# A change to a kernel

A Trainium2 kernel in raw Bass. Each change is traced through the code before it is run; then its result is given, and at the end why.

## The kernel

This version passes the check below.

~~~python
from contextlib import ExitStack
import concourse.bass as bass
from concourse import mybir
F32 = mybir.dt.float32
F32R = mybir.dt.float32r
U16 = mybir.dt.uint16
ALU = mybir.AluOpType
ACT = mybir.ActivationFunctionType
AX_X = mybir.AxisListType.X
LEAST = -3.4028235e38
P = 128
CH = 32
SPT = P // CH
E = 8
def adaln_ffn_program(nc: bass.Bass, x, cond, wk, proj, b_row, lora_b, consts, out):
    TOK, D = x.shape
    TILES = TOK // P
    C = D // P
    B = TOK // CH
    K = wk.shape[0]
    HALF = (proj.shape[1] // C - P) // 2
    ER = lora_b.shape[0]
    R = ER // E
    BH, HH, EH = D // 2, ER // 2, E // 2
    assert HALF == BH + HH + EH and ER == P
    OG = P // CH
    NG = CH // OG
    EARLY = 8
    LAST = TILES - 1
    TRANSPOSE_AT, LORA_AT, LATE_LORA_AT = 12, 20, 14
    BY_DMA = range(EARLY, TILES - 4)
    SMALL = HALF - BH
    QUARTER = HALF // 2
    SIDE = QUARTER - SMALL
    BUFS = 3
    def out_buffer(t):
        return t % 2 if t < EARLY else (2, 0, 1)[(t - EARLY) % BUFS]
    def last_in_buffer(t):
        return max((u for u in range(t) if out_buffer(u) == out_buffer(t)), default=None)
    ctx = ExitStack()
    with ctx:
        def sb(name, shape, dt=F32):
            return ctx.enter_context(nc.sbuf_tensor(name, shape, dt))
        def sem(name):
            return ctx.enter_context(nc.semaphore(name))
        xs = sb("xs", [P, TILES + 1, D])
        mixm = sb("mixm", [P, TILES, P])
        y_hi = sb("y_hi", [P, 2, C, P], F32R)
        y_lo = sb("y_lo", [P, 2, C, P], F32R)
        proj_raw = sb("proj_raw", [P, C, 2 * HALF + P])
        proj_sum = sb("proj_sum", [P, 2, HALF])
        v0 = sb("v0", [P, 2, HALF])
        proj_hi = sb("proj_hi", [P, C, 2, HALF], F32R)
        proj_lo = sb("proj_lo", [P, C, 2, HALF], F32R)
        lb_raw = sb("lb_raw", [P, D])
        lb_hi = sb("lb_hi", [P, 2 * D], F32R)
        lb_lo = sb("lb_lo", [P, 2 * D], F32R)
        csum_all = sb("csum", [P, 2 * (HALF + SMALL)])
        ones = sb("ones", [P, P])
        warm_r = sb("warm_r", [P, 2 * P], F32R)
        ones8 = sb("ones8", [P, E])
        b_base = sb("b_base", [P, D])
        ab_row = sb("ab_row", [P, 2, D])
        warm = sb("warm", [P, 1])
        cond_sb = sb("cond_sb", [P, cond.shape[1]])
        const_sb = sb("const_sb", [P, consts.shape[1]])
        wk_sb = sb("wk_sb", [P, wk.shape[1]])
        h0 = sb("h0", [P, B])
        h1 = sb("h1", [P, B])
        lg = sb("lg", [B, K])
        nmx = sb("nmx", [B, 1])
        ex = sb("ex", [B, K])
        esum = sb("esum", [B, 1])
        rsum = sb("rsum", [B, 1])
        att = sb("att", [B, P])
        attT = sb("attT", [P, B])
        abias = sb("abias", [P, TILES, 1])
        zb = sb("zb", [P, TILES, E])
        tau = sb("tau", [P, 2])
        hb = sb("hb", [P, 2, ER])
        g = sb("g", [P, 2, ER])
        g_parts = sb("g_parts", [P, 2, 2, ER], U16)
        gT_parts = sb("gT_parts", [P, 2, 2, P], U16)
        gT = sb("gT", [P, 2, P])
        gT_hi = sb("gT_hi", [P, 2, P], F32R)
        gT_lo = sb("gT_lo", [P, 2, P], F32R)
        at = 0
        def columns(n, tile):
            nonlocal at
            at += n
            return tile[:, at - n:at]
        embT, w0, w1, w2, b2, b_router, b0, b1 = (columns(n, cond_sb) for n in (B, P, P, K, K, E, 1, 1))
        at = 0
        ident, inv_k = (columns(n, const_sb) for n in (P, E))
        ps_y_all = ctx.enter_context(nc.psum_tensor("ps_y", [P, 2, 512], F32))
        ps_o_all = ctx.enter_context(nc.psum_tensor("ps_o", [P, 2 * BUFS, 512], F32))
        ps_o_flat = ps_o_all[:, :, :].rearrange("p b n -> p (b n)")
        def ps_y(p):
            return ps_y_all[:, p, :].rearrange("p (c n) -> p c n", c=C)
        def ps_out(t):
            b = 2 * out_buffer(t)
            return ps_o_all[:, b:b + 2, :]
        def ps_half(t, h):
            return ps_out(t)[:, h, SMALL * (1 - h):SMALL * (1 - h) + HALF]
        def ps_base(t):
            return ps_out(t)[:, :, SMALL:HALF]
        def ps_small(t):
            b = 2 * out_buffer(t) * 512 + HALF
            return ps_o_flat[:, b:b + 2 * (512 - HALF)].rearrange("p (h n) -> p h n", h=2)[:, :, 0:SMALL]
        def ps_gT(t):
            return ps_out(t)[:, 1, HALF:HALF + P]
        csum_base = csum_all[:, :].rearrange("p (h n) -> p h n", h=2)[:, :, 0:BH]
        csum_small = csum_all[:, BH:BH + 2 * SMALL].rearrange("p (h n) -> p h n", h=2)
        def raw(c):
            return proj_raw[:, c, 0:2 * HALF].rearrange("p (h n) -> p h n", h=2)
        def route_scratch(bank, first):
            return [bank[:, first + n * E:first + (n + 1) * E] for n in range(5)]
        ps_mid_last, ps_outer_last = ps_out(LAST)[:, 0, 0:HALF], ps_out(LAST)[:, 1, 0:HALF]
        ps_small_last = ps_mid_last[:, SIDE:SIDE + 2 * SMALL].rearrange("p (h n) -> p h n", h=2)
        ps_mid_base = ps_out(LAST)[:, 0, 0:2 * (HALF - SIDE)].rearrange("p (h n) -> p h n", h=2)[:, :, 0:SIDE]
        ps_outer_base = ps_outer_last.rearrange("p (h n) -> p h n", h=2)
        ps_gT_last = ps_y_all[:, LAST % 2, 256:256 + P]
        ps_scratch_last = ps_out(LAST)[:, 0, :]
        def mid(row):
            return row[:, QUARTER:QUARTER + 2 * SIDE].rearrange("p (h n) -> p h n", h=2)
        def outer(row):
            return row[:, 0:2 * (D - QUARTER)].rearrange("p (h n) -> p h n", h=2)[:, :, 0:QUARTER]
        ps_h0, ps_h1, ps_lg = ps_y_all[:, 0, 0:B], ps_y_all[:, 1, 0:B], ps_y_all[:, 0, 128:128 + K]
        ps_attT, ps_abias = ps_y_all[:, 1, 128:128 + B], ps_o_all[:, 3, 384:384 + B]
        ps_warm = ps_o_all[:, 3, 0:2 * P]
        ps_csum = ps_o_all[:, 2:4, 0:HALF]
        ps_csum_base = ps_o_flat[:, 2 * 512:2 * 512 + 2 * (512 + SMALL)].rearrange("p (h n) -> p h n", h=2)[:, :, 0:BH]
        ps_csum_small = ps_o_flat[:, 2 * 512 + BH:3 * 512 + BH].rearrange("p (h n) -> p h n", h=2)[:, :, 0:SMALL]
        ps_agg = ps_o_all[:, 4:6, :].rearrange("p c (g b) -> p (c g) b", b=B)
        cond_in, wk_in, b_row_in, const_in, lb_in = (sem(n) for n in ("cond_in", "wk_in", "b_row_in", "const_in", "lb_in"))
        proj_in = [sem(f"proj_in{c}") for c in range(C)]
        x_in = [sem(f"x_in{t}") for t in range(TILES)]
        warm_set, warmed, stored, ones_set, ones8_set = (sem(n) for n in ("warm_set", "warmed", "stored", "ones_set", "ones8_set"))
        h0_mm, h0_done, h1_mm, h1_done, lg_mm = (sem(n) for n in ("h0_mm", "h0_done", "h1_mm", "h1_done", "lg_mm"))
        soft, exp_done, att_done = sem("soft"), sem("exp_done"), sem("att_done")
        att_mm, attT_done, abias_mm, abias_done = (sem(n) for n in ("att_mm", "attT_done", "abias_mm", "abias_done"))
        agg_mm, mixm_zeroed, mixm_act, mixm_dve = (sem(n) for n in ("agg_mm", "mixm_zeroed", "mixm_act", "mixm_dve"))
        proj_hi_done = [sem(f"proj_hi_done{c}") for c in range(C)]
        csum_mm, wk_zeroed, att_zeroed = sem("csum_mm"), sem("wk_zeroed"), sem("att_zeroed")
        csum_small_done, csum_base_done = sem("csum_small_done"), sem("csum_base_done")
        proj_added, proj_sum_done = sem("proj_added"), sem("proj_sum_done")
        v0_mm, v0_act, v0_dve = sem("v0_mm"), sem("v0_act"), sem("v0_dve")
        proj_lo_done = [sem(f"proj_lo_done{c}") for c in range(C)]
        lb_hi_done, lb_lo_done = sem("lb_hi_done"), sem("lb_lo_done")
        zb_part, zb_done = sem("zb_part"), sem("zb_done")
        x_ab_done, x_sum_done, ab_row_done = sem("x_ab_done"), sem("x_sum_done"), sem("ab_row_done")
        y_mm, y_hi_done, y_lo_done = sem("y_mm"), sem("y_hi_done"), sem("y_lo_done")
        proj_mm, g_done, gT_mm, gT_hi_done, gT_lo_done = (sem(n) for n in ("proj_mm", "g_done", "gT_mm", "gT_hi_done", "gT_lo_done"))
        parted, gT_in, joined = sem("parted"), sem("gT_in"), sem("joined")
        z_done, zs_done, cs_done, tau_done, wgt_done = (sem(n) for n in ("z_done", "zs_done", "cs_done", "tau_done", "wgt_done"))
        out_mm, out_done = sem("out_mm"), sem("out_done")
        half_mm, half_done = sem("half_mm"), sem("half_done")
        mid_mm, mid_done, outer_mm, outer_done = (sem(n) for n in ("mid_mm", "mid_done", "outer_mm", "outer_done"))
        x_t = x.rearrange("(t p) d -> t p d", p=P)
        out_t = out.rearrange("(t p) d -> t p d", p=P)
        block = ctx.enter_context(nc.Block())
        @block.sync
        def _(sp):
            def load(t):
                sp.dma_start(xs[:, t, :], x_t[t]).then_inc(x_in[t], 16)
            def store(t):
                sp.wait_ge(out_done, t + 1)
                sp.dma_start(out_t[t], xs[:, t, :]).then_inc(stored, 16)
            sp.dma_start(cond_sb[:, :], cond).then_inc(cond_in, 16)
            w = proj.shape[1] // C
            for c in range(C):
                sp.dma_start(proj_raw[:, c, :], proj[:, c * w:(c + 1) * w]).then_inc(proj_in[c], 16)
                if c == 0:
                    sp.dma_start(const_sb[:, :], consts).then_inc(const_in, 16)
                    sp.wait_ge(wk_zeroed, 1)
                    sp.dma_start(wk_sb[0:K, :], wk).then_inc(wk_in, 16)
            load(1)
            load(2)
            sp.dma_start(lb_raw[:, :], lora_b).then_inc(lb_in, 16)
            load(0)
            sp.dma_start(b_base[:, :], b_row.broadcast_to([P, D])).then_inc(b_row_in, 16)
            for t in range(3, TILES):
                load(t)
            for t in range(LAST - 1):
                store(t)
            xs_last = xs[:, LAST:TILES + 1, :].rearrange("p t d -> p (t d)")
            sp.wait_ge(mid_done, 1)
            sp.dma_start(mid(out_t[LAST]), mid(xs_last)).then_inc(stored, 16)
            sp.wait_ge(half_done, 1)
            sp.dma_start(out_t[LAST - 1][:, 0:BH], xs[:, LAST - 1, 0:BH]).then_inc(stored, 16)
            sp.wait_ge(stored, 16 * (TILES + 3))
        @block.gpsimd
        def _(pool):
            nc.gpsimd.memset(warm[:, :], 0.0).then_inc(warm_set, 1)
            nc.gpsimd.memset(ones[:, :], 1.0).then_inc(ones_set, 1)
            nc.gpsimd.memset(warm_r[:, :].bitcast(F32), 0.0).then_inc(ones_set, 1)
            nc.gpsimd.memset(ones8[:, :], 1.0).then_inc(ones8_set, 1)
            nc.gpsimd.memset(mixm[:, 0:EARLY, :], 0.0).then_inc(mixm_zeroed, 1)
            nc.gpsimd.memset(mixm[:, EARLY:TILES, :], 0.0).then_inc(mixm_zeroed, 1)
            def residual(t):
                if t == 0:
                    pool.wait_ge(x_in[0], 16)
                else:
                    pool.wait_ge(y_mm, t)
                pool.wait_ge(ab_row_done, t + 1)
                nc.gpsimd.tensor_tensor(xs[:, t, :], xs[:, t, :], ab_row[:, t % 2, :], ALU.add).then_inc(x_ab_done, 1)
                pool.wait_ge(b_row_in, 16)
                pool.wait_ge(x_ab_done, t + 1)
                nc.gpsimd.tensor_tensor(xs[:, t, :], xs[:, t, :], b_base[:, :], ALU.add).then_inc(x_sum_done, 1)
            def lo_proj(c):
                pool.wait_ge(proj_hi_done[c], 1)
                nc.gpsimd.tensor_tensor(proj_lo[:, c, :, :], raw(c), proj_hi[:, c, :, :].bitcast(F32),
                                        ALU.subtract).then_inc(proj_lo_done[c], 1)
            pool.wait_ge(proj_in[0], 16)
            pool.wait_ge(proj_in[1], 16)
            nc.gpsimd.tensor_tensor(proj_sum[:, :, :], raw(0), raw(1), ALU.add).then_inc(proj_added, 1)
            for c in range(2, C):
                pool.wait_ge(proj_in[c], 16)
                pool.wait_ge(proj_added, c - 1)
                nc.gpsimd.tensor_tensor(proj_sum[:, :, :], proj_sum[:, :, :], raw(c),
                                        ALU.add).then_inc(proj_added if c < C - 1 else proj_sum_done, 1)
            lo_proj(2)
            pool.wait_ge(abias_done, SPT)
            pool.wait_ge(csum_small_done, 1)
            pool.wait_ge(cond_in, 16)
            for h in range(2):
                zh = zb[:, :, EH * h:EH * h + EH]
                nc.gpsimd.tensor_tensor(zh, abias[:, :, :].broadcast_to([P, TILES, EH]),
                                        csum_small[:, h, HH:SMALL].unsqueeze(1).broadcast_to([P, TILES, EH]),
                                        ALU.mult).then_inc(zb_part, 1)
            pool.wait_ge(zb_part, 2)
            nc.gpsimd.tensor_tensor(zb[:, :, :], zb[:, :, :], b_router.unsqueeze(1).broadcast_to([P, TILES, E]),
                                    ALU.add).then_inc(zb_done, 1)
            for t in range(TILES):
                residual(t)
        @block.scalar
        def _(act):
            def hi_y(t):
                act.wait_ge(y_mm, t)
                nc.scalar.copy(y_hi[:, t % 2, :, :], ps_y(t % 2)).then_inc(y_hi_done, 1)
            def hi_proj(c):
                act.wait_ge(proj_in[c], 16)
                nc.scalar.copy(proj_hi[:, c, :, :], raw(c)).then_inc(proj_hi_done[c], 1)
            def scale_csum(t):
                if t >= 2:
                    act.wait_ge(x_ab_done, t - 1)
                nc.scalar.activation(ab_row[:, t % 2, :].rearrange("p (h n) -> p h n", h=2), csum_base,
                                     ACT.Copy, scale=abias[:, t, :]).then_inc(ab_row_done, 1)
            def hi_gT(t, ps, count):
                act.wait_ge(gT_mm, count if t < EARLY else count - len(BY_DMA))
                nc.scalar.copy(gT_hi[:, t % 2, :], ps).then_inc(gT_hi_done, 1)
            def part_g(t):
                p, n = t % 2, t - BY_DMA[0] + 1
                act.wait_ge(g_done, t + 1)
                nc.scalar.copy(g_parts[:, p, :, :], g[:, p, :].bitcast(U16).rearrange("p (n h) -> p h n", h=2)).then_inc(parted, 1)
                act.wait_ge(parted, n)
                act.dma_start_transpose(gT_parts[:, p, :, :], g_parts[:, p, :, :].rearrange("p h n -> p (h n)")).then_inc(gT_in, 16)
            def join_g(t):
                p, n = t % 2, t - BY_DMA[0] + 1
                act.wait_ge(gT_in, 16 * n)
                nc.scalar.copy(gT[:, p, :].bitcast(U16).rearrange("p (n h) -> p h n", h=2), gT_parts[:, p, :, :]).then_inc(joined, 1)
                act.wait_ge(joined, n)
                nc.scalar.copy(gT_hi[:, p, :], gT[:, p, :]).then_inc(gT_hi_done, 1)
            def lay_out_mix(tiles, pairs):
                for j, s in pairs:
                    q = slice(CH * s, CH * s + CH)
                    cp = nc.scalar.copy(mixm[q, tiles, q].rearrange("p t (g j) -> p j t g", j=OG)[:, j],
                                        ps_agg[CH * j:CH * j + CH].rearrange("p g (t s) -> p s t g", s=SPT)[:, s, tiles])
                return cp
            act.wait_ge(warm_set, 1)
            nc.scalar.activation(warm[:, :], warm[:, :], ACT.Gelu).then_inc(warmed, 1)
            act.wait_ge(cond_in, 16)
            act.wait_ge(h0_mm, 1)
            nc.scalar.activation(h0[:, :], ps_h0, ACT.Gelu, bias=b0).then_inc(h0_done, 1)
            act.wait_ge(h1_mm, 1)
            nc.scalar.activation(h1[:, :], ps_h1, ACT.Gelu, bias=b1).then_inc(h1_done, 1)
            act.wait_ge(warmed, 1)
            nc.scalar.activation(warm[:, :], warm[:, :], ACT.Exp).then_inc(warmed, 1)
            act.wait_ge(soft, 2)
            nc.scalar.activation(ex[:, :], lg[:, :], ACT.Exp, bias=nmx[:, :],
                                 accum_out=esum[:, :]).then_inc(exp_done, 1)
            for c in range(1, C):
                hi_proj(c)
            quadrants = [(j, s) for j in range(OG // 2) for s in range(SPT)]
            act.wait_ge(agg_mm, 1)
            act.wait_ge(mixm_zeroed, 1)
            lay_out_mix(slice(0, EARLY), quadrants).then_inc(mixm_act, 1)
            act.wait_ge(v0_mm, 1)
            nc.scalar.copy(v0[:, 0, :], ps_out(0)[:, 0, 0:HALF]).then_inc(v0_act, 1)
            hi_y(1)
            act.wait_ge(csum_small_done, 1)
            nc.scalar.copy(csum_base, ps_csum_base).then_inc(csum_base_done, 1)
            act.wait_ge(abias_done, SPT)
            act.wait_ge(csum_base_done, 1)
            scale_csum(0)
            hi_y(2)
            act.wait_ge(lb_in, 16)
            nc.scalar.copy(lb_hi[:, 0:D], lb_raw[:, :]).then_inc(lb_hi_done, 1)
            act.wait_ge(mixm_zeroed, 2)
            for t in range(LAST - 1):
                if t > 0:
                    hi_y(t + 2)
                if t - 1 in BY_DMA:
                    join_g(t - 1)
                if t in BY_DMA:
                    part_g(t)
                scale_csum(t + 1)
                if t not in BY_DMA:
                    hi_gT(t, ps_gT(t), t + 1)
                if t < 4:
                    cp = lay_out_mix(slice(EARLY, TILES), quadrants[2 * t:2 * t + 2])
                    if t == 3:
                        cp.then_inc(mixm_act, 1)
            scale_csum(LAST)
            hi_gT(LAST, ps_gT_last, LAST)
            hi_gT(LAST - 1, ps_gT(LAST - 1), TILES)
            row = out_t[LAST].rearrange("p (h n) -> p h n", h=2)
            xs_last = xs[:, LAST:TILES + 1, :].rearrange("p t d -> p (t d)")
            act.wait_ge(outer_done, 1)
            act.dma_start(row[:, 0, 0:QUARTER], outer(xs_last)[:, 0]).then_inc(stored, 16)
            act.dma_start(row[:, 1, BH - QUARTER:BH], outer(xs_last)[:, 1]).then_inc(stored, 16)
            act.wait_ge(half_done, 2)
            act.dma_start(out_t[LAST - 1][:, BH:D], xs[:, LAST - 1, BH:D]).then_inc(stored, 16)
        @block.vector
        def _(dve):
            nc.vector.memset(wk_sb[:, :], 0.0).then_inc(wk_zeroed, 1)
            nc.vector.memset(att[:, :], 0.0).then_inc(att_zeroed, 1)
            def lo_proj(c):
                dve.wait_ge(proj_hi_done[c], 1)
                nc.vector.tensor_tensor(proj_lo[:, c, :, :], raw(c), proj_hi[:, c, :, :].bitcast(F32),
                                        ALU.subtract).then_inc(proj_lo_done[c], 1)
            dve.wait_ge(proj_in[0], 16)
            nc.vector.tensor_copy(proj_hi[:, 0, :, :], raw(0)).then_inc(proj_hi_done[0], 1)
            lo_proj(0)
            dve.wait_ge(lg_mm, 1)
            dve.wait_ge(cond_in, 16)
            nc.vector.tensor_tensor(lg[:, :], ps_lg, b2, ALU.add).then_inc(soft, 1)
            dve.wait_ge(soft, 1)
            nc.vector.tensor_reduce(nmx[:, :], lg[:, :], AX_X, ALU.max, negate=True).then_inc(soft, 1)
            dve.wait_ge(exp_done, 1)
            nc.vector.reciprocal(rsum[:, :], esum[:, :]).then_inc(soft, 1)
            dve.wait_ge(soft, 3)
            dve.wait_ge(att_zeroed, 1)
            nc.vector.tensor_scalar(att[:, 0:K], ex[:, :], rsum[:, :], None, ALU.mult).then_inc(att_done, 1)
            dve.wait_ge(att_mm, 1)
            nc.vector.tensor_copy(attT[:, :], ps_attT).then_inc(attT_done, 1)
            quadrants = [(j, s) for j in range(OG // 2, OG) for s in range(SPT)]
            def lay_out_mix(tiles, pairs):
                for j, s in pairs:
                    q = slice(CH * s, CH * s + CH)
                    cp = nc.vector.tensor_copy(mixm[q, tiles, q].rearrange("p t (g j) -> p j t g", j=OG)[:, j],
                                               ps_agg[CH * j:CH * j + CH].rearrange("p g (t s) -> p s t g", s=SPT)[:, s, tiles])
                return cp
            dve.wait_ge(abias_mm, 1)
            for s in range(SPT):
                q = slice(CH * s, CH * s + CH)
                nc.vector.tensor_copy(abias[q, :, 0], ps_abias[q].rearrange("p (t s) -> p s t", s=SPT)[:, s]).then_inc(abias_done, 1)
            lo_proj(1)
            dve.wait_ge(agg_mm, 1)
            dve.wait_ge(mixm_zeroed, 1)
            lay_out_mix(slice(0, EARLY), quadrants).then_inc(mixm_dve, 1)
            dve.wait_ge(v0_mm, 2)
            nc.vector.tensor_copy(v0[:, 1, :], ps_out(0)[:, 1, 0:HALF]).then_inc(v0_dve, 1)
            dve.wait_ge(csum_mm, 1)
            nc.vector.tensor_copy(csum_small, ps_csum_small).then_inc(csum_small_done, 1)
            lo_proj(3)
            def lo_y(t):
                dve.wait_ge(y_hi_done, t)
                nc.vector.tensor_tensor(y_lo[:, t % 2, :, :], ps_y(t % 2), y_hi[:, t % 2, :, :].bitcast(F32),
                                        ALU.subtract).then_inc(y_lo_done, 1)
            lo_y(1)
            dve.wait_ge(zb_done, 1)
            dve.wait_ge(ones8_set, 1)
            dve.wait_ge(const_in, 16)
            def lo_gT(t, ps, count):
                dve.wait_ge(gT_hi_done, count)
                nc.vector.tensor_tensor(gT_lo[:, t % 2, :], ps, gT_hi[:, t % 2, :].bitcast(F32),
                                        ALU.subtract).then_inc(gT_lo_done, 1)
            def route(t, ps, scratch, count):
                p = t % 2
                z, zs, cs, tau_k, wgt = scratch
                dve.wait_ge(proj_mm, count)
                nc.vector.tensor_tensor(z.rearrange("p (h e) -> p h e", h=2), ps[:, :, HH:HH + EH],
                                        zb[:, t, :].rearrange("p (h e) -> p h e", h=2), ALU.add).then_inc(z_done, 1)
                nc.vector.scalar_tensor_tensor(hb[:, p, :].rearrange("p (h n) -> p h n", h=2), csum_small[:, :, 0:HH],
                                               abias[:, t, :], ps[:, :, 0:HH],
                                               ALU.mult, ALU.add)
                dve.wait_ge(z_done, count)
                nc.vector.max(zs, z).then_inc(zs_done, 1)
                dve.wait_ge(zs_done, count)
                nc.vector.tensor_tensor_scan(cs, ones8[:, :], zs, -1.0, ALU.mult, ALU.add).then_inc(cs_done, 1)
                dve.wait_ge(cs_done, count)
                nc.vector.tensor_tensor_reduce(tau_k, cs, inv_k, 1.0, LEAST, ALU.mult, ALU.max,
                                               tau[:, p:p + 1]).then_inc(tau_done, 1)
                dve.wait_ge(tau_done, count)
                nc.vector.tensor_scalar(wgt, z, tau[:, p:p + 1], 0.0,
                                        ALU.subtract, ALU.max).then_inc(wgt_done, 1)
                dve.wait_ge(wgt_done, count)
                nc.vector.tensor_tensor(g[:, p, :].rearrange("p (e r) -> p e r", e=E),
                                        hb[:, p, :].rearrange("p (e r) -> p e r", e=E),
                                        wgt.unsqueeze(2).broadcast_to([P, E, R]), ALU.mult).then_inc(g_done, 1)
            def finish(t):
                dve.wait_ge(x_sum_done, t + 1)
                dve.wait_ge(out_mm, t + 1)
                nc.vector.tensor_tensor(xs[:, t, :].rearrange("p (h n) -> p h n", h=2), ps_base(t),
                                        xs[:, t, :].rearrange("p (h n) -> p h n", h=2), ALU.add).then_inc(out_done, 1)
            for t in range(LAST - 1):
                route(t, ps_small(t), route_scratch(ps_out(t)[:, 0, :], HALF + SMALL), t + 1)
                if t == 0:
                    dve.wait_ge(lb_hi_done, 1)
                    nc.vector.tensor_tensor(lb_lo[:, 0:D], lb_raw[:, :], lb_hi[:, 0:D].bitcast(F32),
                                            ALU.subtract).then_inc(lb_lo_done, 1)
                else:
                    lo_y(t + 2)
                if t - 1 in BY_DMA:
                    lo_gT(t - 1, gT[:, (t - 1) % 2, :], t)
                if t not in BY_DMA:
                    lo_gT(t, ps_gT(t), t + 1)
                if t == 0:
                    lo_y(2)
                    dve.wait_ge(mixm_zeroed, 2)
                if t < 4:
                    cp = lay_out_mix(slice(EARLY, TILES), quadrants[2 * t:2 * t + 2])
                    if t == 3:
                        cp.then_inc(mixm_dve, 1)
                if t == LAST - 2:
                    route(LAST, ps_small_last, route_scratch(ps_scratch_last, HALF), LAST)
                if t - 1 in BY_DMA:
                    finish(t - 1)
                if t not in BY_DMA:
                    finish(t)
            lo_gT(LAST, ps_gT_last, LAST)
            route(LAST - 1, ps_small(LAST - 1), route_scratch(ps_out(LAST - 1)[:, 0, :], HALF + SMALL), TILES)
            xs_last = xs[:, LAST:TILES + 1, :].rearrange("p t d -> p (t d)")
            dve.wait_ge(x_sum_done, TILES)
            dve.wait_ge(mid_mm, 1)
            nc.vector.tensor_tensor(mid(xs_last), ps_mid_base, mid(xs_last), ALU.add).then_inc(mid_done, 1)
            lo_gT(LAST - 1, ps_gT(LAST - 1), TILES)
            dve.wait_ge(outer_mm, 1)
            nc.vector.tensor_tensor(outer(xs_last), ps_outer_base, outer(xs_last), ALU.add).then_inc(outer_done, 1)
            for h in range(2):
                dve.wait_ge(half_mm, h + 1)
                xh = xs[:, LAST - 1, h * BH:(h + 1) * BH]
                nc.vector.tensor_tensor(xh, ps_base(LAST - 1)[:, h], xh, ALU.add).then_inc(half_done, 1)
        @block.tensor
        def _(pe):
            def keep_busy(n):
                for _ in range(n):
                    nc.tensor.matmul(ps_warm, warm_r[:, 0:P], warm_r[:, :], start=True, stop=True)
            def first_tile(c, h):
                if h == 0:
                    pe.wait_ge(proj_in[c], 16)
                mm = nc.tensor.matmul(ps_out(0)[:, h, 0:HALF], proj_raw[:, c, 2 * HALF:], proj_raw[:, c, h * HALF:(h + 1) * HALF],
                                      start=(c == 0), stop=(c == C - 1), skip_group_check=True)
                if c == C - 1:
                    mm.then_inc(v0_mm, 1)
            pe.wait_ge(ones_set, 2)
            keep_busy(8)
            pe.wait_ge(cond_in, 16)
            nc.tensor.matmul(ps_h0, w0, embT, start=True, stop=True).then_inc(h0_mm, 1)
            keep_busy(3)
            pe.wait_ge(h0_done, 1)
            nc.tensor.matmul(ps_h1, w1, h0[:, :], start=True, stop=True).then_inc(h1_mm, 1)
            first_tile(0, 0)
            pe.wait_ge(h1_done, 1)
            nc.tensor.matmul(ps_lg, h1[:, :], w2, start=True, stop=True).then_inc(lg_mm, 1)
            first_tile(0, 1)
            first_tile(1, 0)
            pe.wait_ge(att_done, 1)
            pe.wait_ge(const_in, 16)
            nc.tensor.transpose(ps_attT, att[:, :], ident).then_inc(att_mm, 1)
            first_tile(1, 1)
            pe.wait_ge(attT_done, 1)
            pe.wait_ge(wk_in, 16)
            nc.tensor.matmul(ps_abias, wk_sb[:, NG * P:], attT[:, :], start=True, stop=True).then_inc(abias_mm, 1)
            for n in range(NG):
                mm = nc.tensor.matmul(ps_agg[:, n, :], wk_sb[:, n * P:(n + 1) * P], attT[:, :], start=True, stop=True)
            mm.then_inc(agg_mm, 1)
            for c in range(2, C):
                for h in range(2):
                    first_tile(c, h)
            pe.wait_ge(abias_done, SPT)
            pe.wait_ge(proj_sum_done, 1)
            for h in range(2):
                mm = nc.tensor.matmul(ps_csum[:, h, :], ones[:, :], proj_sum[:, h, :], start=True, stop=True)
            mm.then_inc(csum_mm, 1)
            def mix_chunk(t, c, ps):
                return nc.tensor.matmul(ps[:, c, :], xs[:, t, c * P:(c + 1) * P], mixm[:, t, :], start=True, stop=True)
            def mix(t):
                pe.wait_ge(x_in[t], 16)
                for c in range(C):
                    mm = mix_chunk(t, c, ps_y(t % 2))
                mm.then_inc(y_mm, 1)
            def project(t, first, last):
                for m in range(first, last):
                    c, n, h = m // 6, m % 6 // 2, m % 2
                    a, b = ((y_hi, proj_hi), (y_hi, proj_lo), (y_lo, proj_hi))[n]
                    if t == 1 and m % 6 == 0:
                        pe.wait_ge(proj_hi_done[c], 1)
                        pe.wait_ge(proj_lo_done[c], 1)
                    mm = nc.tensor.matmul(ps_half(t, h), a[:, t % 2, c, :], b[:, c, h, :],
                                          start=(m < 2), stop=(m >= 6 * C - 2), skip_group_check=True)
                return mm
            def transpose_g(t, ps, count, start=False):
                pe.wait_ge(g_done, count)
                nc.tensor.matmul(ps, g[:, t % 2, :], ident, is_transpose=True, start=start, stop=True,
                                 skip_group_check=True).then_inc(gT_mm, 1)
            def lora_half(t, h):
                for n, (a, b) in enumerate(((gT_hi, lb_hi), (gT_hi, lb_lo), (gT_lo, lb_hi))):
                    mm = nc.tensor.matmul(ps_base(t)[:, h], a[:, t % 2, :], b[:, h * BH:(h + 1) * BH],
                                          start=False, stop=(n == 2), skip_group_check=True)
                return mm
            def lora_out(t):
                pe.wait_ge(gT_lo_done, t + 1)
                lora_half(t, 0)
                lora_half(t, 1).then_inc(out_mm, 1)
            pe.wait_ge(mixm_act, 1)
            pe.wait_ge(mixm_dve, 1)
            mix(1)
            pe.wait_ge(v0_act, 1)
            pe.wait_ge(v0_dve, 1)
            for h in range(2):
                mm = nc.tensor.matmul(ps_half(0, h), mixm[:, 0, :], v0[:, h, :], start=True, stop=True,
                                      skip_group_check=True)
            mm.then_inc(proj_mm, 1)
            mix(2)
            for t in range(1, LAST - 1):
                pe.wait_ge(y_lo_done, t)
                if t == 1:
                    pe.wait_ge(csum_small_done, 1)
                    pe.wait_ge(csum_base_done, 1)
                if last_in_buffer(t) is not None:
                    pe.wait_ge(out_done, last_in_buffer(t) + 1)
                project(t, 0, TRANSPOSE_AT)
                if t - 1 not in BY_DMA:
                    transpose_g(t - 1, ps_gT(t - 1), t)
                project(t, TRANSPOSE_AT, LATE_LORA_AT)
                if t - 2 in BY_DMA:
                    lora_out(t - 2)
                project(t, LATE_LORA_AT, LORA_AT)
                if t == 1:
                    pe.wait_ge(lb_lo_done, 1)
                if t - 1 not in BY_DMA:
                    lora_out(t - 1)
                project(t, LORA_AT, 6 * C).then_inc(proj_mm, 1)
                if t + 2 == EARLY:
                    pe.wait_ge(mixm_act, 2)
                    pe.wait_ge(mixm_dve, 2)
                mix(t + 2)
            pe.wait_ge(y_lo_done, LAST - 1)
            pe.wait_ge(out_done, last_in_buffer(LAST - 1) + 1)
            project(LAST - 1, 0, 3 * C)
            transpose_g(LAST - 2, ps_gT(LAST - 2), LAST - 1)
            def project_last(cols, ps, first, last):
                for m in range(first, last):
                    c, (a, b) = m // 3, ((y_hi, proj_hi), (y_hi, proj_lo), (y_lo, proj_hi))[m % 3]
                    quarters = b[:, c, :, :].rearrange("p h n -> p (h n)").rearrange("p (q n) -> p q n", q=4)
                    mm = nc.tensor.matmul(ps, a[:, LAST % 2, c, :], quarters[:, cols, :], start=(m == 0),
                                          stop=(m == 3 * C - 1), skip_group_check=True)
                return mm
            def lora_last(ps, cols):
                for n, (a, b) in enumerate(((gT_hi, lb_hi), (gT_hi, lb_lo), (gT_lo, lb_hi))):
                    mm = nc.tensor.matmul(ps, a[:, LAST % 2, :], cols(b), start=False, stop=(n == 2), skip_group_check=True)
                return mm
            MID, OUTER = slice(1, 3), slice(0, 4, 3)
            pe.wait_ge(y_lo_done, LAST)
            pe.wait_ge(out_done, last_in_buffer(LAST) + 1)
            project_last(MID, ps_mid_last, 0, 3 * C).then_inc(proj_mm, 1)
            lora_out(LAST - 2)
            project(LAST - 1, 3 * C, LORA_AT)
            transpose_g(LAST, ps_gT_last, LAST, start=True)
            project(LAST - 1, LORA_AT, 6 * C).then_inc(proj_mm, 1)
            project_last(OUTER, ps_outer_last, 0, 2)
            pe.wait_ge(gT_lo_done, LAST)
            lora_last(ps_mid_base, mid).then_inc(mid_mm, 1)
            project_last(OUTER, ps_outer_last, 2, 10)
            transpose_g(LAST - 1, ps_gT(LAST - 1), TILES)
            project_last(OUTER, ps_outer_last, 10, 3 * C)
            lora_last(ps_outer_base, outer).then_inc(outer_mm, 1)
            pe.wait_ge(gT_lo_done, TILES)
            for h in range(2):
                lora_half(LAST - 1, h).then_inc(half_mm, 1)
def kernel(x, cond_128, L0_cond_W0, L0_cond_b0, L0_cond_W1, L0_cond_b1, L0_cond_W2, L0_cond_b2, L0_cond_weight,
           L0_cond_bias_k, L0_ffn_W_base, L0_ffn_b_base, L0_ffn_W_router, L0_ffn_b_router, L0_ffn_lora_A,
           L0_ffn_lora_B):
    import numpy as np
    import concourse.bacc as bacc
    from concourse.bass_utils import run_bass_kernel_spmd
    x = np.asarray(x)
    S, ch, D = x.shape
    _, _, R = L0_ffn_lora_A.shape
    K = L0_cond_W2.shape[1]
    wbT = np.asarray(L0_ffn_W_base).T.reshape(D, 2, D // 2)
    la = np.asarray(L0_ffn_lora_A).transpose(1, 0, 2).reshape(D, 2, E * R // 2)
    wrT = np.asarray(L0_ffn_W_router).T.reshape(D, 2, E // 2)
    x0T = x.reshape(S * ch, D)[:128].T
    halves = [np.concatenate([wbT[:, 0], la[:, 0], wrT[:, 0]], axis=1), np.concatenate([la[:, 1], wrT[:, 1], wbT[:, 1]], axis=1)]
    proj = np.concatenate(halves, axis=1)
    proj = np.concatenate([proj, x0T], axis=1).reshape(D // 128, 128, -1).transpose(1, 0, 2).reshape(128, -1)
    def rows(v):
        return np.repeat(np.asarray(v)[None], 128, axis=0)
    cond = np.concatenate([np.asarray(cond_128).T, np.asarray(L0_cond_W0), np.asarray(L0_cond_W1),
                           np.asarray(L0_cond_W2), rows(L0_cond_b2), rows(L0_ffn_b_router),
                           np.asarray(L0_cond_b0)[:, None], np.asarray(L0_cond_b1)[:, None]], axis=1)
    wk = np.concatenate([np.asarray(L0_cond_weight).reshape(K, -1)] + [np.asarray(L0_cond_bias_k)] * (128 // ch), axis=1)
    b_row = np.asarray(L0_ffn_b_base)[None]
    lora_b = np.asarray(L0_ffn_lora_B).reshape(E * R, D)
    consts = np.zeros((128, 128 + E), np.float32)
    consts[:, :128] = np.eye(128, dtype=np.float32)
    consts[:, 128:] = np.float32(1.0) / np.arange(1, E + 1, dtype=np.float32)
    arrays = {"x_in_dram": x.reshape(S * ch, D), "cond_dram": cond, "wk_dram": wk, "proj_dram": proj,
              "b_row_dram": b_row, "lora_b_dram": lora_b, "consts_dram": consts}
    arrays = {n: np.ascontiguousarray(a) for n, a in arrays.items()}
    nc = bacc.Bacc("TRN2", target_bir_lowering=False, num_devices=1)
    args = [nc.dram_tensor(n, a.shape, mybir.dt.from_np(a.dtype), kind="ExternalInput").ap() for n, a in arrays.items()]
    args.append(nc.dram_tensor("out_dram", (S * ch, D), F32, kind="ExternalOutput").ap())
    adaln_ffn_program(nc, *args)
    r = run_bass_kernel_spmd(nc, [arrays], core_ids=[0])
    return r.results[0]["out_dram"].reshape(S, ch, D)
~~~

## The check

Each version is built for the chip and then run in the instruction-level simulator with its race detector on. The run must end, and the outputs must be finite and agree with the reference within bounds. A version can fail by a data race, a semaphore race, a deadlock, NaN or inf, wrong values, a read of memory that it has not written, or a refusal by the build. The simulator fills memory that was never written with NaN and refuses most reads of bytes that still belong to an earlier tile.

## Change 1, to the kernel above

~~~diff
--- before.py
+++ after.py
@@ -17,7 +17,10 @@
     TILES = TOK // P
     C = D // P
     B = TOK // CH
-    K = wk.shape[0]
+    TERMS, GROUPS = 4, 3
+    ROWS = CH * GROUPS
+    K = CH // TERMS
+    assert wk.shape[0] == ROWS
     HALF = (proj.shape[1] // C - P) // 2
     ER = lora_b.shape[0]
     R = ER // E
@@ -64,16 +67,17 @@
         warm = sb("warm", [P, 1])
         cond_sb = sb("cond_sb", [P, cond.shape[1]])
         const_sb = sb("const_sb", [P, consts.shape[1]])
-        wk_sb = sb("wk_sb", [P, wk.shape[1]])
+        wk_raw = sb("wk_raw", [ROWS, wk.shape[1]])
+        wk_signed = sb("wk_signed", [ROWS, wk.shape[1]], F32R)
+        wk_terms = sb("wk_terms", [ROWS, wk.shape[1]], F32R)
         h0 = sb("h0", [P, B])
         h1 = sb("h1", [P, B])
         lg = sb("lg", [B, K])
         nmx = sb("nmx", [B, 1])
-        ex = sb("ex", [B, K])
         esum = sb("esum", [B, 1])
         rsum = sb("rsum", [B, 1])
-        att = sb("att", [B, P])
-        attT = sb("attT", [P, B])
+        att = sb("att", [B, 2 * GROUPS, 2, K], F32R)
+        attT = sb("attT", [ROWS, B], F32R)
         abias = sb("abias", [P, TILES, 1])
         zb = sb("zb", [P, TILES, E])
         tau = sb("tau", [P, 2])
@@ -89,7 +93,7 @@
             nonlocal at
             at += n
             return tile[:, at - n:at]
-        embT, w0, w1, w2, b2, b_router, b0, b1 = (columns(n, cond_sb) for n in (B, P, P, K, K, E, 1, 1))
+        embT, w0, w1, w2, b2, b_router, b0, b1, sign, is_lo = (columns(n, cond_sb) for n in (B, P, P, K, K, E, 1, 1, 1, 1))
         at = 0
         ident, inv_k = (columns(n, const_sb) for n in (P, E))
         ps_y_all = ctx.enter_context(nc.psum_tensor("ps_y", [P, 2, 512], F32))
@@ -126,7 +130,8 @@
         def outer(row):
             return row[:, 0:2 * (D - QUARTER)].rearrange("p (h n) -> p h n", h=2)[:, :, 0:QUARTER]
         ps_h0, ps_h1, ps_lg = ps_y_all[:, 0, 0:B], ps_y_all[:, 1, 0:B], ps_y_all[:, 0, 128:128 + K]
-        ps_attT, ps_abias = ps_y_all[:, 1, 128:128 + B], ps_o_all[:, 3, 384:384 + B]
+        ps_ex = ps_y_all[:, 0, 136:136 + K]
+        ps_attT, ps_abias = ps_y_all[0:ROWS, 1, 128:128 + B], ps_o_all[:, 3, 384:384 + B]
         ps_warm = ps_o_all[:, 3, 0:2 * P]
         ps_csum = ps_o_all[:, 2:4, 0:HALF]
         ps_csum_base = ps_o_flat[:, 2 * 512:2 * 512 + 2 * (512 + SMALL)].rearrange("p (h n) -> p h n", h=2)[:, :, 0:BH]
@@ -141,7 +146,7 @@
         att_mm, attT_done, abias_mm, abias_done = (sem(n) for n in ("att_mm", "attT_done", "abias_mm", "abias_done"))
         agg_mm, mixm_zeroed, mixm_act, mixm_dve = (sem(n) for n in ("agg_mm", "mixm_zeroed", "mixm_act", "mixm_dve"))
         proj_hi_done = [sem(f"proj_hi_done{c}") for c in range(C)]
-        csum_mm, wk_zeroed, att_zeroed = sem("csum_mm"), sem("wk_zeroed"), sem("att_zeroed")
+        csum_mm, wk_split, warm_r_set = sem("csum_mm"), sem("wk_split"), sem("warm_r_set")
         csum_small_done, csum_base_done = sem("csum_small_done"), sem("csum_base_done")
         proj_added, proj_sum_done = sem("proj_added"), sem("proj_sum_done")
         v0_mm, v0_act, v0_dve = sem("v0_mm"), sem("v0_act"), sem("v0_dve")
@@ -172,8 +177,7 @@
                 sp.dma_start(proj_raw[:, c, :], proj[:, c * w:(c + 1) * w]).then_inc(proj_in[c], 16)
                 if c == 0:
                     sp.dma_start(const_sb[:, :], consts).then_inc(const_in, 16)
-                    sp.wait_ge(wk_zeroed, 1)
-                    sp.dma_start(wk_sb[0:K, :], wk).then_inc(wk_in, 16)
+                    sp.dma_start(wk_raw[:, :], wk).then_inc(wk_in, 16)
             load(1)
             load(2)
             sp.dma_start(lb_raw[:, :], lora_b).then_inc(lb_in, 16)
@@ -191,9 +195,9 @@
             sp.wait_ge(stored, 16 * (TILES + 3))
         @block.gpsimd
         def _(pool):
+            nc.gpsimd.memset(warm_r[:, :].bitcast(F32), 0.0).then_inc(warm_r_set, 1)
             nc.gpsimd.memset(warm[:, :], 0.0).then_inc(warm_set, 1)
             nc.gpsimd.memset(ones[:, :], 1.0).then_inc(ones_set, 1)
-            nc.gpsimd.memset(warm_r[:, :].bitcast(F32), 0.0).then_inc(ones_set, 1)
             nc.gpsimd.memset(ones8[:, :], 1.0).then_inc(ones8_set, 1)
             nc.gpsimd.memset(mixm[:, 0:EARLY, :], 0.0).then_inc(mixm_zeroed, 1)
             nc.gpsimd.memset(mixm[:, EARLY:TILES, :], 0.0).then_inc(mixm_zeroed, 1)
@@ -231,6 +235,7 @@
             pool.wait_ge(zb_part, 2)
             nc.gpsimd.tensor_tensor(zb[:, :, :], zb[:, :, :], b_router.unsqueeze(1).broadcast_to([P, TILES, E]),
                                     ALU.add).then_inc(zb_done, 1)
+            lo_proj(3)
             for t in range(TILES):
                 residual(t)
         @block.scalar
@@ -277,7 +282,7 @@
             act.wait_ge(warmed, 1)
             nc.scalar.activation(warm[:, :], warm[:, :], ACT.Exp).then_inc(warmed, 1)
             act.wait_ge(soft, 2)
-            nc.scalar.activation(ex[:, :], lg[:, :], ACT.Exp, bias=nmx[:, :],
+            nc.scalar.activation(ps_ex, lg[:, :], ACT.Exp, bias=nmx[:, :],
                                  accum_out=esum[:, :]).then_inc(exp_done, 1)
             for c in range(1, C):
                 hi_proj(c)
@@ -323,14 +328,18 @@
             act.dma_start(out_t[LAST - 1][:, BH:D], xs[:, LAST - 1, BH:D]).then_inc(stored, 16)
         @block.vector
         def _(dve):
-            nc.vector.memset(wk_sb[:, :], 0.0).then_inc(wk_zeroed, 1)
-            nc.vector.memset(att[:, :], 0.0).then_inc(att_zeroed, 1)
             def lo_proj(c):
                 dve.wait_ge(proj_hi_done[c], 1)
                 nc.vector.tensor_tensor(proj_lo[:, c, :, :], raw(c), proj_hi[:, c, :, :].bitcast(F32),
                                         ALU.subtract).then_inc(proj_lo_done[c], 1)
             dve.wait_ge(proj_in[0], 16)
             nc.vector.tensor_copy(proj_hi[:, 0, :, :], raw(0)).then_inc(proj_hi_done[0], 1)
+            dve.wait_ge(cond_in, 16)
+            dve.wait_ge(wk_in, 16)
+            nc.vector.tensor_scalar(wk_signed[:, :], wk_raw[:, :], sign[0:ROWS], None, ALU.mult).then_inc(wk_split, 1)
+            dve.wait_ge(wk_split, 1)
+            nc.vector.scalar_tensor_tensor(wk_terms[:, :], wk_raw[:, :], is_lo[0:ROWS], wk_signed[:, :].bitcast(F32),
+                                           ALU.mult, ALU.add).then_inc(wk_split, 1)
             lo_proj(0)
             dve.wait_ge(lg_mm, 1)
             dve.wait_ge(cond_in, 16)
@@ -340,8 +349,12 @@
             dve.wait_ge(exp_done, 1)
             nc.vector.reciprocal(rsum[:, :], esum[:, :]).then_inc(soft, 1)
             dve.wait_ge(soft, 3)
-            dve.wait_ge(att_zeroed, 1)
-            nc.vector.tensor_scalar(att[:, 0:K], ex[:, :], rsum[:, :], None, ALU.mult).then_inc(att_done, 1)
+            att_hi, att_lo = att[:, :, 0, :], att[:, :, 1, :]
+            ex = ps_ex.unsqueeze(1).broadcast_to([B, 2 * GROUPS, K])
+            nc.vector.tensor_scalar(att_hi, ex, rsum[:, :], None, ALU.mult).then_inc(soft, 1)
+            dve.wait_ge(soft, 4)
+            nc.vector.scalar_tensor_tensor(att_lo, ex, rsum[:, :], att_hi.bitcast(F32),
+                                           ALU.mult, ALU.subtract).then_inc(att_done, 1)
             dve.wait_ge(att_mm, 1)
             nc.vector.tensor_copy(attT[:, :], ps_attT).then_inc(attT_done, 1)
             quadrants = [(j, s) for j in range(OG // 2, OG) for s in range(SPT)]
@@ -355,7 +368,6 @@
             for s in range(SPT):
                 q = slice(CH * s, CH * s + CH)
                 nc.vector.tensor_copy(abias[q, :, 0], ps_abias[q].rearrange("p (t s) -> p s t", s=SPT)[:, s]).then_inc(abias_done, 1)
-            lo_proj(1)
             dve.wait_ge(agg_mm, 1)
             dve.wait_ge(mixm_zeroed, 1)
             lay_out_mix(slice(0, EARLY), quadrants).then_inc(mixm_dve, 1)
@@ -363,7 +375,7 @@
             nc.vector.tensor_copy(v0[:, 1, :], ps_out(0)[:, 1, 0:HALF]).then_inc(v0_dve, 1)
             dve.wait_ge(csum_mm, 1)
             nc.vector.tensor_copy(csum_small, ps_csum_small).then_inc(csum_small_done, 1)
-            lo_proj(3)
+            lo_proj(1)
             def lo_y(t):
                 dve.wait_ge(y_hi_done, t)
                 nc.vector.tensor_tensor(y_lo[:, t % 2, :, :], ps_y(t % 2), y_hi[:, t % 2, :, :].bitcast(F32),
@@ -454,7 +466,7 @@
                                       start=(c == 0), stop=(c == C - 1), skip_group_check=True)
                 if c == C - 1:
                     mm.then_inc(v0_mm, 1)
-            pe.wait_ge(ones_set, 2)
+            pe.wait_ge(warm_r_set, 1)
             keep_busy(8)
             pe.wait_ge(cond_in, 16)
             nc.tensor.matmul(ps_h0, w0, embT, start=True, stop=True).then_inc(h0_mm, 1)
@@ -468,19 +480,23 @@
             first_tile(1, 0)
             pe.wait_ge(att_done, 1)
             pe.wait_ge(const_in, 16)
-            nc.tensor.transpose(ps_attT, att[:, :], ident).then_inc(att_mm, 1)
+            nc.tensor.transpose(ps_attT, att[:, :, :, :].bitcast(F32).rearrange("p g n k -> p (g n k)"), ident).then_inc(att_mm, 1)
             first_tile(1, 1)
+            def aggregate(n, ps):
+                q, at = slice(n // 4 * CH, n // 4 * CH + CH), n % 4 * P
+                return nc.tensor.matmul(ps, wk_terms[q, at:at + P], attT[q, :], start=True, stop=True)
             pe.wait_ge(attT_done, 1)
-            pe.wait_ge(wk_in, 16)
-            nc.tensor.matmul(ps_abias, wk_sb[:, NG * P:], attT[:, :], start=True, stop=True).then_inc(abias_mm, 1)
+            pe.wait_ge(wk_split, 2)
+            aggregate(NG, ps_abias).then_inc(abias_mm, 1)
             for n in range(NG):
-                mm = nc.tensor.matmul(ps_agg[:, n, :], wk_sb[:, n * P:(n + 1) * P], attT[:, :], start=True, stop=True)
+                mm = aggregate(n, ps_agg[:, n, :])
             mm.then_inc(agg_mm, 1)
             for c in range(2, C):
                 for h in range(2):
                     first_tile(c, h)
             pe.wait_ge(abias_done, SPT)
             pe.wait_ge(proj_sum_done, 1)
+            pe.wait_ge(ones_set, 1)
             for h in range(2):
                 mm = nc.tensor.matmul(ps_csum[:, h, :], ones[:, :], proj_sum[:, h, :], start=True, stop=True)
             mm.then_inc(csum_mm, 1)
@@ -599,10 +615,14 @@
     proj = np.concatenate([proj, x0T], axis=1).reshape(D // 128, 128, -1).transpose(1, 0, 2).reshape(128, -1)
     def rows(v):
         return np.repeat(np.asarray(v)[None], 128, axis=0)
+    is_lo = (np.arange(128) // (2 * K) % 2).astype(np.float32)[:, None]
+    sign = 1 - 2 * is_lo
     cond = np.concatenate([np.asarray(cond_128).T, np.asarray(L0_cond_W0), np.asarray(L0_cond_W1),
                            np.asarray(L0_cond_W2), rows(L0_cond_b2), rows(L0_ffn_b_router),
-                           np.asarray(L0_cond_b0)[:, None], np.asarray(L0_cond_b1)[:, None]], axis=1)
+                           np.asarray(L0_cond_b0)[:, None], np.asarray(L0_cond_b1)[:, None], sign, is_lo], axis=1)
     wk = np.concatenate([np.asarray(L0_cond_weight).reshape(K, -1)] + [np.asarray(L0_cond_bias_k)] * (128 // ch), axis=1)
+    wk = np.concatenate([wk, np.zeros((K, 3 * 128), wk.dtype)], axis=1)
+    wk = np.repeat(wk.reshape(K, 3, -1).transpose(1, 0, 2)[:, None], 32 // K, axis=1).reshape(96, -1)
     b_row = np.asarray(L0_ffn_b_base)[None]
     lora_b = np.asarray(L0_ffn_lora_B).reshape(E * R, D)
     consts = np.zeros((128, 128 + E), np.float32)
~~~

### Trace

1. The diff, hunk by hunk.
 - Constants: TERMS=4, GROUPS=3, ROWS=96, K=8, with an assert on `wk.shape[0]`.
 - SBUF: `wk_sb` becomes `wk_raw`, `wk_signed`, `wk_terms` (96 rows, the last two F32R). `ex` goes. `att` is [B,6,2,8] F32R and `attT` is [96,B] F32R.
 - `cond_sb` gains the columns `sign` and `is_lo`.
 - PSUM: `ps_ex` at ps_y bank 0, columns 136:144; `ps_attT` on 96 partitions.
 - Semaphores: `wk_zeroed` and `att_zeroed` go; `wk_split` and `warm_r_set` come.
 - SP: the wk load has no wait.
 - Pool: the `warm_r` memset moves first; `lo_proj(3)` is added after `zb_done`.
 - ACT: Exp writes `ps_ex`.
 - DVE: two memsets go, the wk split is added, `att` is written as hi and lo, `lo_proj(1)` moves later and `lo_proj(3)` leaves.
 - PE: new first wait, bitcast transpose, `aggregate`, and a wait on `ones_set`.
 - Host: `sign`, `is_lo`, and wk rearranged.

2. Shapes. `ps_agg` splits 1024 columns into groups of B and must give the 8 groups that `mixm` expects, so B=128 and TILES=32. `ps_y` with `c=C`, n=128 gives C=4 and D=512. The old wk was K by 1024+128=1152. Three more blocks of 128 make 1536 = 3*512. The host reshape gives (8,3,512), then (3,8,512), then four copies, (3,4,8,512), then (96,512). The assert holds, provided `L0_cond_W2` has 8 columns; the real value is not printed, but all the host arithmetic (`32 // K`, `2 * K`) is consistent with 8. SBUF growth is about 6 KiB at most against 208 KiB usable; `xs` is 33*2048=67,584 bytes and the remaining tiles come to roughly 90 KiB, so the sum is not near the limit.

3. Do the new cond columns line up? The host appends `sign, is_lo` after b0 and b1, and the unpacking reads `b0, b1, sign, is_lo` with widths 1,1,1,1. Both are float32 [128,1]. They line up.

4. Do the signs fit the row layout? Row r within a 32-row group is term r//8, index k=r%8. `is_lo` is r//16%2: terms 0 and 1 get 0, terms 2 and 3 get 1. `wk_signed` = round(wk*sign), so hi on terms 0,1 and -hi on terms 2,3. `wk_terms` = wk*is_lo + wk_signed, so hi on terms 0,1 and wk-hi on terms 2,3. Negation commutes with symmetric rounding. For `att`, the flat position is g*16+n*8+k with n=0 hi, n=1 lo, repeated for g=0..5. Within 32 rows this is hi, lo, hi, lo. The four products are hi*hi, hi*lo, lo*hi, lo*lo, each once, and their sum is the whole product. The values hold to the same split precision the y and proj matmuls rely on.

5. Does `aggregate` index correctly? n=0: rows 0:32, columns 0:128. n=3: rows 0:32, columns 384:512. n=4: rows 32:64, columns 0:128. n=7: columns 384:512. NG=8: rows 64:96, columns 0:128, which is wk column 1024, the start of the bias block. Both operands start at the same partition, 0, 32 or 64, which the Trainium skill's TensorE page gives as legal row tile positions. The name `at` is local to `aggregate`, so the outer `at` is untouched.

6. Can different row tiles now write one PSUM bank at once? The Trainium skill's PSUM page warns that TensorE writes from different row tiles of one tiling mode into one bank and quadrant collide. With B=128, `ps_agg` groups 0..3 are ps_o bank 4 (row tile 0) and groups 4..7 are bank 5 (row tile 32). `ps_abias` is bank 3 (row tile 64). Neighbours: `first_tile(1, 1)` before goes to bank 1 and `first_tile(2, 0)` after to bank 0. `ps_csum` returns to bank 3 only after `pe.wait_ge(abias_done, SPT)`. Among the `aggregate` matmuls each bank sees one row tile, so the collision condition is not met between them.

7. The PSUM `ps_ex`. Its columns 136:144 lie beside `ps_lg` at 128:136. ACT writes after `act.wait_ge(soft, 2)`; soft reaches 1 only when the DVE add that reads `ps_lg` ends, and 2 after the reduce, so no other engine is in the bank. PE meanwhile runs `first_tile` on ps_o banks 0 and 1. DVE reads `ps_ex` after `dve.wait_ge(exp_done, 1)`. ACT then runs `hi_proj`, SBUF only. The next PE write of bank y0 is `mix(2)`, and PE has by then passed `pe.wait_ge(att_done, 1)`, the increment of the last reader. The ACT write is fp32, legal in PSUM.

8. DVE operands. `att_hi` has one PSUM input with a zero-step broadcast [128,6,8] and a pointer scalar. `att_lo` takes `ex` from PSUM and `att_hi` from SBUF, one PSUM tensor only, as the PSUM page requires. The order is (ex*rsum)-att_hi, matching in0, scalar, in1 as `hb` uses them. The wk stt has both inputs at partition 0, and 96-row pointer scalars. The F32R tiles are written under their own F32R names by DVE arithmetic, so matmul operands come from rounding writers.

9. Same-engine read-after-write on DVE needs semaphores by the VectorE page. `wk_signed` increments `wk_split`, then `dve.wait_ge(wk_split, 1)`, then `wk_terms`. `rsum` is covered by `soft, 3`, `att_hi` by `soft, 4`. All soft increments come from DVE in a chain, and ACT's wait at 2 cannot be met by a different one, because the third waits on `exp_done`.

10. Never-written bytes. With the `att` memset gone, `att_hi` and `att_lo` together cover all 6*2*8=96 columns. The transpose reads [128,96] and writes `ps_attT` [96,128]; the copy reads exactly those 96 rows. `aggregate` outputs 128 partitions, because the stationary block has 128 columns. `wk_raw` is filled whole by its DMA, and DVE waits for `wk_in` 16 and `cond_in` 16. Every read has a writer.

11. Removed and moved waits. No user of `wk_zeroed` or `att_zeroed` remains. `keep_busy` waits on `warm_r_set`, whose memset fills all 256 columns. `ones` is read only after `pe.wait_ge(ones_set, 1)`, its sole increment. PE reads `wk_terms` after `wk_split` 2.

12. Could the moves form a cycle? DVE now waits early for `wk_in`, whose DMA waits on nothing. `lo_proj(1)` follows `csum_mm`; PE issues that matmul before its `proj_lo_done[1]` wait in `project(1, ...)`. `csum_mm` needs `proj_sum_done` from Pool, which comes before Pool's waits on `abias_done` and `csum_small_done`. Pool's `lo_proj(3)` needs `proj_hi_done[3]`, issued by ACT before its `agg_mm` wait. `zb_done` precedes `lo_proj(3)`, so DVE's wait on `zb_done` is not held by it. Each `proj_lo_done[c]` still has one increment: c=0,1 on DVE and 2,3 on Pool. No cycle.

13. Weighing. No fault was met. The riskiest new access is the 32-row F32R matmul set writing banks 3, 4 and 5 from three row tiles; `n // 4` pairs each row tile with its own bank and closes it. The residue is an unseen builder rule on F32R operands or the unprinted input K. The forecast is a pass.

Verdict before the run: it passes the check (chance of passing: 88 in 100).

### Result

The version passed the check. It also gave the right result on a Trainium2 chip.

## Why change 1 passed

A near version failed with a data race:

~~~text
PsumBankConflict: PSUM bank conflict (core 0): PE WRITE(ps_o) and the earlier PE WRITE(ps_o) both use PSUM bank 6, partitions 0-31, and nothing orders them: the earlier instruction is PE instruction #23 and engine PE is only synchronized with PE instructions through #18. PSUM collision: two Tensor Engine matmuls from different row tiles (stationary operands at SBUF partitions 0 and 32, tiling mode 32x128) write the same PSUM bank quadrant (partitions 0-127 and 0-127) without ordering. The PE array runs different row tiles of one tiling mode concurrently; on trn2 this is NRT error 1004 (PSUM_COLLISION) at 4 or more fp32 columns per matmul and silently wrong sums at 1-2 columns.
[cut]
~~~

From that version to this one:

~~~diff
--- before.py
+++ after.py
@@ -484,5 +484,5 @@
             first_tile(1, 1)
             def aggregate(n, ps):
-                q, at = slice(n // 3 * CH, n // 3 * CH + CH), n % 3 * P
+                q, at = slice(n // 4 * CH, n // 4 * CH + CH), n % 4 * P
                 return nc.tensor.matmul(ps, wk_terms[q, at:at + P], attT[q, :], start=True, stop=True)
             pe.wait_ge(attT_done, 1)
@@ -622,4 +622,5 @@
                            np.asarray(L0_cond_b0)[:, None], np.asarray(L0_cond_b1)[:, None], sign, is_lo], axis=1)
     wk = np.concatenate([np.asarray(L0_cond_weight).reshape(K, -1)] + [np.asarray(L0_cond_bias_k)] * (128 // ch), axis=1)
+    wk = np.concatenate([wk, np.zeros((K, 3 * 128), wk.dtype)], axis=1)
     wk = np.repeat(wk.reshape(K, 3, -1).transpose(1, 0, 2)[:, None], 32 // K, axis=1).reshape(96, -1)
     b_row = np.asarray(L0_ffn_b_base)[None]
~~~

The new weak spot is that `aggregate` cuts the contraction into 32-row groups, so its matmuls run as separate row tiles. The skill's PSUM page states the deciding rule: two unordered TensorE writes from different row tiles of one tiling mode into one bank and quadrant collide, and software must order them or keep them apart.

`q, at = slice(n // 4 * CH, n // 4 * CH + CH), n % 4 * P` keeps them apart. With B = 128, `ps_agg[:, n, :]` is 512 bytes, four to a bank. n = 0 to 3 use row tile 0 in ps_o bank 4, n = 4 to 7 row tile 32 in bank 5, and NG = 8 row tile 64 in bank 3 (`ps_abias`).

The near version used `n // 3`. There n = 2 comes from row tile 0 and n = 3 from row tile 32, both in ps_o bank 4. The message names bank 6 and stationary operands at partitions 0 and 32; after the two banks of `ps_y`, ps_o bank 4 is bank 6. The pair is therefore likely n = 2 and n = 3, though the message does not name them. The three zero blocks added on the host make 1536 columns, so each row group holds four blocks and `n % 4 * P` reaches the right one.

The chip run of this version also gave the right result; the near version has no chip run printed.

The trace in hindsight. The forecast was right. Step 6 decided it, pairing row tiles 0, 32 and 64 with banks 4, 5 and 3.

Step 2 is false once. "the remaining tiles come to roughly 90 KiB": they come to about 100 KiB, so with `xs` the total is about 166 KiB, still under 208.

Step 6 also leaves out `ps_warm`, an earlier whole-array write to bank 3. PE waits on the softmax chain before `ps_abias`.

The result settles step 2's doubt over the width of `L0_cond_W2` and step 13's over builder rules for F32R operands.

To carry over. When a change splits a matmul's contraction into 32-row groups, list for each matmul its row tile and its PSUM bank, and check that no bank quadrant takes unordered writes from two row tiles.
